# A change to a kernel

A Trainium2 kernel in raw Bass. Each change is traced through the code before it is run; then its result is given, and at the end why.

## The inputs

From the reference program:

~~~python
kernel_name = 'mk_macaron_d2_jaxref_r4_19f759'
~~~

The reference program's inputs, by name, type and shape:

~~~text
L0_attn_hidden_states: float32 [2, 2048, 256]
L0_attn_Wq: float32 [256, 256]
L0_attn_bq: float32 [256]
L0_attn_Wk: float32 [256, 256]
L0_attn_bk: float32 [256]
L0_attn_Wv: float32 [256, 256]
L0_attn_bv: float32 [256]
L0_attn_W1: float32 [256, 256]
L0_attn_b1: float32 [256]
L0_attn_W2: float32 [256, 16]
L0_attn_b2: float32 [16]
L0_ffn_wg: float32 [256, 8]
L0_ffn_W: float32 [8, 256, 256]
L0_ffn_b: float32 [8, 256]
L1_attn_W_in: float32 [256, 256]
L1_attn_b_in: float32 [256]
L1_attn_W_out: float32 [256, 256]
L1_attn_b_out: float32 [256]
L1_attn_decay: float32 []
L1_attn_mix: float32 []
L1_ffn_Wg: float32 [256, 8]
L1_ffn_bg: float32 [8]
L1_ffn_W1: float32 [8, 256, 256]
L1_ffn_b1: float32 [8, 256]
L1_ffn_W2: float32 [8, 256, 256]
L1_ffn_b2: float32 [8, 256]
~~~

## The kernel

This version passes the check below. Parts that the changes do not touch are left out, as marked.

~~~python
from collections import namedtuple
import numpy as np
import concourse.bass as bass
from concourse import mybir
ALU = mybir.AluOpType
ACT = mybir.ActivationFunctionType
AX_X = mybir.AxisListType.X
F32 = mybir.dt.float32
BF16 = mybir.dt.bfloat16
I32 = mybir.dt.int32
F32R = mybir.dt.float32r
P = 128
B, S = 2, 2048
D = 256
KD = D // P
T = B * S
NT = T // P
TB = S // P
E = 8
CAP = T // E
NJ0 = T // P
NJ1 = 40
RW = D + 3
REGION = T + P
SPARE = E * REGION
GROUP = 8
NG = NT // GROUP
CUTS = ((0, 4), (4, 8), (8, 16), (16, 24), (24, 32))
H = 16
DH = D // H
BANK = 512
# ... lines 32 to 34 left out
VC = 2 * DH + 2
# ... lines 36 to 39 left out
RING_X = 5
# ... lines 41 to 44 left out
LN_HALF = ((0, 4), (4, 12), (12, 16))
# ... lines 46 to 50 left out
class Steps:
    def __init__(self, eng, sem):
        self.eng, self.sem, self.n = eng, sem, 0
    def mark(self, ins):
        ins.then_inc(self.sem, 1)
        self.n += 1
        return self.n
    def until(self, n):
        self.eng.wait_ge(self.sem, n)
    def step(self, ins):
        self.until(self.mark(ins))
class Area:
    def __init__(self, nc, stage, at):
        self.nc, self.stage, self.at = nc, stage, at
    def take(self, name, shape, dt=F32):
        size = {F32: 4, F32R: 4, I32: 4, BF16: 2}[dt] * int(np.prod(shape[1:]))
        self.at = (self.at + 31) // 32 * 32
        t = self.nc.alloc_sbuf_tensor_at(self.stage + name, shape, dt, offset=self.at)
        self.at += size
        return t
def cut_of(t):
    return next(i for i, (lo, hi) in enumerate(CUTS) if lo <= t < hi)
def tiles_of(ap):
    return ap.rearrange("(t p) d -> p t d", p=P)
SEMS = (
# ... lines 76 to 84 stand in the diff
    "zq zk zq_stored vmm val ztr nkt u_made held hi rest mid third held_parts "
    "qb_in0 qb_in1 sign_d sign_a acc sum nf n2 ctx "
    "mix_in scal mix_xn mix_turned mix_xt mix_zero mix_edge mix_old mix_inp mix_h mix_ht mix_state mix_o mix_tmp mix_x"
).split()
Sems = namedtuple("Sems", SEMS)
def plan(nc, a, out):
    k = Names()
    k.nc, k.a, k.out = nc, a, out
    k.s = Sems(*[nc.alloc_semaphore(n) for n in SEMS])
    k.vs = Steps(nc.vector, k.s.dve_step)
# ... lines 95 to 107 stand in the diff
    k.XTR = m.take("normed_T", [P, 3, 2, KD, P])
    k.LNR = k.XTR[:, :, :, :, :].rearrange("p r i k c -> p r i (k c)")
    k.STATS = m.take("ln_stats", [P, 8, 6])
    k.MV = m.take("ln_mean_var", [P, NT, 2])
    k.SD, k.RSTD, k.SHIFTS = (m.take(n, [P, NT]) for n in ("ln_std", "ln_rstd", "ln_shift"))
    k.LG, k.SC, k.TMP = (m.take(n, [P, E, GROUP]) for n in ("logits", "score", "route_tmp"))
    k.CHOSEN = m.take("chosen_bf", [P, E, GROUP + 1], BF16)
    k.POS = m.take("position", [P, 2, E, GROUP + 1])
# ... lines 116 to 121 stand in the diff
    k.TJ = m.take("tile_f", [P, 4, NJ1])
    k.EXI = m.take("tile_columns", [P, NJ1], I32)
    k.ROWI = m.take("tile_row", [P, NJ1], I32)
    k.PADI = m.take("pad_rows", [P, E], I32)
    k.PAD = m.take("pad_source", [P, RW - 1 + E])
# ... lines 127 to 131 left out
    k.REV = m.take("rank_of_expert", [P, E])
# ... lines 133 to 140 left out
    k.bank = [nc.alloc_psum_tensor(f"bank{i}", [P, BANK], F32) for i in range(8)]
    stages = m.at
    k.top0 = plan_moe0(Area(nc, "a_", stages), True)
    plan_attention(k, Area(nc, "b_", stages))
    w = Area(nc, "", stages)
# ... lines 146 to 154 stand in the diff
    return k
def plan_moe0(m, first):
    t = Names()
# ... lines 158 to 174 stand in the diff
def plan_attention(k, m):
    t = k.at = Names()
    xn = k.XN[:, :, :].rearrange("p t d -> p (t d)")
    t.XT = [xn[:, 0:KD * S].rearrange("p (k n) -> p k n", k=KD)]
    at = KD * S
    t.QTM, t.KTM, t.NKT = (xn[:, at + i * TB * H:at + (i + 1) * TB * H].rearrange("p (t h) -> p t h", t=TB) for i in range(3))
# ... lines 181 to 227 left out
def dve_add(k, stage, t):
    nc, s = k.nc, k.s
# ... lines 230 to 236 stand in the diff
    nc, s = k.nc, k.s
    for first in range(lo, hi, 8):
        chunk = range(first, min(first + 8, hi))
        marks = []
        for t in chunk:
            if stage == "route0":
                if t in [c[0] for c in CUTS]:
# ... lines 244 to 262 left out
def act_deviation(k, n, lo, hi):
    k.nc.scalar.wait_ge(k.s.stat, n + 1)
    k.nc.scalar.activation(k.SD[:, lo:hi], k.MV[:, lo:hi, 1], ACT.Sqrt, bias=k.EPS[:, 0:1]).then_inc(k.s.std, 1)
def dve_scale(k, n, lo, hi):
# ... lines 267 to 269 left out
    nc.vector.scalar_tensor_tensor(out=k.SHIFTS[:, lo:hi], in0=k.MV[:, lo:hi, 0], scalar=-1.0, in1=k.RSTD[:, lo:hi],
                                   op0=ALU.mult, op1=ALU.mult).then_inc(k.s.scale, 1)
# ... lines 272 to 275 left out
def pe_route(k, r):
    nc, s = k.nc, k.s
    pairs, at, g0 = NT // 2, r * NT // 2, r * NG
# ... lines 279 to 282 left out
    for n in range(pairs + LAG + 2):
        if n < pairs:
            nc.tensor.wait_ge(s.xn, r * NT + 2 * n + 2)
            if n >= 3:
                nc.tensor.wait_ge(s.xtr, at + n - 2)
# ... lines 288 to 291 left out
            ins.then_inc(s.turned, 1)
        p = n - LAG - 1
        if 0 <= p < pairs:
            nc.tensor.wait_ge(s.xtr, at + p + 1)
            if p >= 2:
                nc.tensor.wait_ge(s.lt, at + p - 1)
# ... lines 298 to 301 left out
            ins.then_inc(s.logit, 1)
        p = n - LAG - 2
        if 0 <= p < pairs:
            g = 2 * p // GROUP
            nc.tensor.wait_ge(s.lt, at + p + 1)
            if 2 * p % GROUP == 0 and g >= 2:
                nc.tensor.wait_ge(s.pos, g0 + g - 1)
# ... lines 309 to 312 left out
            ins.then_inc(s.lgt, 1)
            if 2 * (p + 1) % GROUP == 0:
                before = k.bank[5][:, 0:E * (GROUP + 1)].rearrange("p (e t) -> p e t", e=E)
                nc.tensor.wait_ge(s.chosen, g0 + g + 1)
# ... lines 317 to 320 left out
                ins.then_inc(s.counted, 1)
def act_route(k, r):
    nc, s = k.nc, k.s
    stage, n0 = f"route{r}", LN_BASE[f"route{r}"]
    pairs, at = NT // 2, r * NT // 2
# ... lines 326 to 328 left out
    for n in range(pairs + LAG + 2):
        for t in (2 * n, 2 * n + 1) if n < pairs else ():
# ... lines 331 to 335 left out
            act_normalise(k, t, k.XN[:, t, 0:D]).then_inc(s.xn, 1)
        p = n - LAG
        if 0 <= p < pairs:
            nc.scalar.wait_ge(s.turned, at + p + 1)
            if p >= 3:
                nc.scalar.wait_ge(s.logit, at + p - 2)
            nc.scalar.activation(k.XTR[:, p % 3, :, :, :].rearrange("p i k c -> p (i k c)"), k.bank[p % 3][:, :],
                                 ACT.Copy).then_inc(s.xtr, 1)
        p = n - LAG - 2
        if 0 <= p < pairs:
            nc.scalar.wait_ge(s.logit, at + p + 1)
            if p >= 3:
                nc.scalar.wait_ge(s.lgt, at + p - 2)
            if p == 0 and r:
                nc.scalar.wait_ge(s.stage_end, 5 * (0, 2, 3, 5)[r])
            nc.scalar.activation(k.LT[r][:, p % 3, :], k.bank[3 + p % 2][0:E, 0:2 * P], ACT.Copy).then_inc(s.lt, 1)
    if r < 2:
        nc.scalar.wait_ge(s.gaps, NG * (r + 1))
        nc.scalar.activation(k.GAPS[:, :, :], k.GAPS[:, :, :], ACT.Exp).then_inc(s.exps, 1)
def dve_route(k, r):
    nc, s = k.nc, k.s
    stage, n0 = f"route{r}", LN_BASE[f"route{r}"]
    pairs = NT // 2
# ... lines 359 to 373 left out
    if r < 2:
        nc.vector.wait_ge(s.exps, r + 1)
        k.vs.step(nc.vector.tensor_reduce(k.r_den[:, :], k.GAPS[:, :, :], AX_X, ALU.add))
        k.vs.step(nc.vector.reciprocal(k.r_gate[:, :], k.r_den[:, :]))
# ... lines 378 to 387 stand in the diff
    by_tile = lambda ap: ap.rearrange("p e t -> p t e")
    over_e = lambda ap: ap[:, lo:hi].unsqueeze(1).broadcast_to([P, E, GROUP])
    over_t = lambda ap, n=GROUP: ap.unsqueeze(2).broadcast_to([P, E, n])
    lg = k.bank[6 + g % 2][:, 0:GROUP * E].rearrange("p (t e) -> p e t", e=E)
    nc.vector.wait_ge(s.lgt, r * NT // 2 + (g + 1) * GROUP // 2)
    if r >= 2:
        step(nc.vector.tensor_tensor(k.LG[:, :, :], lg, over_t(k.BG1[:, :]), ALU.add))
# ... lines 395 to 399 left out
    nc.vector.tensor_tensor(k.CHOSEN[:, :, 0:GROUP], k.SC[:, :, :], over_e(k.r_rank), ALU.is_equal).then_inc(s.chosen, 1)
    nc.vector.wait_ge(s.chosen, r * NG + g + 1)
    if r < 2:
        nc.vector.tensor_tensor(k.GAPS[:, lo:hi, :].rearrange("p t e -> p e t"), lg, over_e(k.r_max),
                                ALU.subtract).then_inc(s.gaps, 1)
    start = k.POS[:, (g - 1) % 2, :, GROUP] if g else k.REGCOL[:, :]
    pos = k.POS[:, g % 2, :, :]
    before = k.bank[5][:, 0:E * (GROUP + 1)].rearrange("p (e t) -> p e t", e=E)
    nc.vector.wait_ge(s.counted, r * NG + g + 1)
    nc.vector.tensor_tensor(pos, before, over_t(start, GROUP + 1), ALU.add).then_inc(s.pos, 1)
    nc.vector.wait_ge(s.pos, r * NG + g + 1)
    if r >= 2 and g == NG - 1:
        nc.vector.tensor_copy(k.PADI[:, :], pos[:, :, GROUP]).then_inc(s.pads_from, 1)
    step(nc.vector.tensor_tensor(k.TMP[:, :, :], k.CHOSEN[:, :, 0:GROUP], pos[:, :, 0:GROUP], ALU.mult))
    step(nc.vector.tensor_reduce(k.r_slot[:, lo:hi], by_tile(k.TMP[:, :, :]), AX_X, ALU.add))
    nc.vector.tensor_copy(k.SLOT[:, lo:hi], k.r_slot[:, lo:hi]).then_inc(s.slot, 1)
def dve_tables(k):
    nc, s, step = k.nc, k.s, k.vs.step
    over_j = lambda ap: ap.unsqueeze(1).broadcast_to([P, NJ1, E])
    tile_j = k.JCOL[:, :].unsqueeze(2).broadcast_to([P, NJ1, E])
    CE, LE, TJ = k.CE, k.LE, k.TJ
    cnt = CE[:, 3, :]
# ... lines 422 to 432 left out
    step(nc.vector.tensor_tensor(CE[:, 3, :], CE[:, 3, :], k.REGCOL[:, :], ALU.add))
    step(nc.vector.tensor_tensor(LE[:, 2, :, :], over_j(CE[:, 2, :]), tile_j, ALU.is_le))
    step(nc.vector.tensor_tensor(LE[:, 0, :, :], LE[:, 2, :, :], LE[:, 1, :, :], ALU.subtract))
    step(nc.vector.tensor_reduce(TJ[:, 1, :], LE[:, 0, :, :], AX_X, ALU.add))
    step(nc.vector.tensor_tensor(LE[:, 2, :, :], LE[:, 0, :, :], over_j(CE[:, 3, :]), ALU.mult))
    step(nc.vector.tensor_reduce(TJ[:, 2, :], LE[:, 2, :, :], AX_X, ALU.add))
    step(nc.vector.tensor_tensor(TJ[:, 3, :], k.JROW[:, 0, :], k.JROW[:, 1, :], ALU.subtract))
# ... lines 440 to 466 stand in the diff
        nc.sync.wait_ge(s.stage_end, 5 * 2)
    for c in range(KD):
# ... lines 469 to 487 stand in the diff
            layer, c = divmod(n // 3, KD)
            if n // 3:
                nc.sync.wait_ge(s.raw_in, 16 * (n // 3))
            nc.sync.dma_start(k.w_raw[layer, c].rearrange("p (e f) -> p e f", e=E),
# ... lines 492 to 521 stand in the diff
    pairs, at = NJ0 // 2, r * NJ0 // 2
    for n in range(-1, pairs):
        j = n + 1
        if j < pairs:
            nc.tensor.wait_ge(xs_in[j % RING_X], xs_count(r, j))
            if j >= 3:
                nc.tensor.wait_ge(s.xst, at + j - 2)
# ... lines 529 to 532 left out
            ins.then_inc(s.xs_turned, 1)
        if n >= 0:
            e = 2 * n // (CAP // P)
            if n == 0:
                nc.tensor.wait_ge(s.w0_in, 48 * (r + 1))
            nc.tensor.wait_ge(s.xst, at + n + 1)
            if n >= 3:
                nc.tensor.wait_ge(s.ys, at + n - 2)
# ... lines 541 to 544 left out
            ins.then_inc(s.expert, 1)
def xs_count(m, j):
    before = 16 * sum(len(range(j % RING_X, NJ0 // 2, RING_X)) for _ in range(min(m, 2)))
    before += 32 * sum(len(range(j % RING_X, NJ1 // 2, RING_X)) for _ in range(max(m - 2, 0)))
    return before + (16 if m < 2 else 32) * (j // RING_X + 1)
def act_moe0(k, r):
    nc, s, t = k.nc, k.s, k.top0[r]
    pairs, at = NJ0 // 2, r * NJ0 // 2
    for n in range(-1, pairs):
        j = n + 1
        if j < pairs:
            nc.scalar.wait_ge(s.xs_turned, at + j + 1)
            if j >= 3:
                nc.scalar.wait_ge(s.expert, at + j - 2)
            nc.scalar.activation(t.XST[:, j % 3, :, :, :].rearrange("p i k c -> p (i k c)"), k.bank[j % 3][:, :],
                                 ACT.Copy).then_inc(s.xst, 1)
        if r == 1 and n > 1 and n % 3 == 1 and n // 3 - 1 < 2 * KD:
            part = n // 3 - 1
            layer, c = divmod(part, KD)
            nc.scalar.wait_ge(s.raw_in, 16 * (part + 1))
# ... lines 565 to 577 stand in the diff
            part = n // 3 - 1
            layer, c = divmod(part, KD)
            nc.vector.wait_ge(s.split_hi, part + 1)
# ... lines 581 to 589 stand in the diff
            for i in range(3):
                ins = nc.gpsimd.tensor_copy(k.BIAS3[:, n, i, :], k.BIAS[:, n, :])
                if i == 2:
                    ins.then_inc(s.bias_split, 1)
# ... lines 594 to 634 stand in the diff
    pairs, at = NJ1 // 2, m * NJ1 // 2
    column = {}
    nc.tensor.wait_ge(s.split_lo, 2 * KD)
    nc.tensor.wait_ge(s.bparts_in, 32)
    nc.tensor.wait_ge(s.tables, m + 1)
    for n in range(pairs + 4):
        j = n - 4
        if 0 <= j < pairs:
            nc.tensor.wait_ge(s.m_hlo, at + j + 1)
            if j >= 2:
                nc.tensor.wait_ge(s.m_ys, at + j - 1)
# ... lines 646 to 668 left out
        if 0 <= j < pairs:
            nc.tensor.wait_ge(xs_in[j % RING_X], xs_count(m + 2, j))
# ... lines 671 to 676 left out
            ins.then_inc(s.m_turned, 1)
def pe_layer(k, bank, SRC, layer, j, column):
    nc, r = k.nc, j % 3
    for i in range(2):
        where = bass.ds(column[2 * j + i], D)
# ... lines 682 to 690 left out
def act_moe1(k, m):
    nc, s, t = k.nc, k.s, k.top1[m]
    pairs, at = NJ1 // 2, m * NJ1 // 2
    nc.scalar.wait_ge(s.stage_end, 5 * (3, 5)[m])
    for n in range(pairs + 4):
# ... lines 696 to 710 left out
        if 0 <= j < pairs:
            nc.scalar.wait_ge(s.m_turned, at + j + 1)
# ... lines 713 to 716 left out
def dve_moe1(k, m):
    nc, s, t = k.nc, k.s, k.top1[m]
    xs_in = (s.xs_in0, s.xs_in1, s.xs_in2, s.xs_in3, s.xs_in4)
    back = (s.back0, s.back1, s.back2)
    pairs, at = NJ1 // 2, m * NJ1 // 2
    nc.vector.wait_ge(s.stage_end, 5 * (3, 5)[m])
    for n in range(pairs + 4):
        j = n - 4
# ... lines 725 to 732 stand in the diff
                    xs = t.XS[:, j % RING_X, i, :]
                    mark = k.vs.mark(nc.vector.tensor_scalar(ys[:, i, :], xs[:, 0:D], xs[:, D + 2:D + 3], xs[:, D + 1:D + 2],
                                                             ALU.mult, ALU.add))
                k.vs.until(mark)
                nc.vector.wait_ge(s.m_second, at + j + 1)
                nc.vector.scalar_tensor_tensor(out=ys, in0=bank[:, :].rearrange("p (i d) -> p i d", i=2), scalar=0.5, in1=ys,
                                               op0=ALU.mult, op1=ALU.add).then_inc(s.m_ys, 1)
            else:
                nc.vector.wait_ge(s.m_second, at + j + 1)
                nc.vector.tensor_copy(ys.rearrange("p i d -> p (i d)"), bank[:, :]).then_inc(s.m_ys, 1)
        j = n - 3
        if 0 <= j < pairs:
            hi, lo = (t.HT[:, side, j % 3, :, :, :].rearrange("p i k c -> p (i k c)") for side in range(2))
            nc.vector.wait_ge(s.m_hhi, at + j + 1)
            nc.vector.tensor_tensor(lo, k.bank[4 + j % 2][:, :], hi.bitcast(F32), ALU.subtract).then_inc(s.m_hlo, 1)
        j = n - 1
        if 0 <= j < pairs:
            hi, lo = (t.XST[:, side, j % 3, :, :, :].rearrange("p i k c -> p (i k c)") for side in range(2))
            nc.vector.wait_ge(s.m_hi, at + j + 1)
# ... lines 752 to 765 stand in the diff
    for n in ("wq", "wk", "wv", "wp1"):
        nc.sync.dma_start(t.W[n], a[n].rearrange("(k p) n -> p k n", p=P)).then_inc(s.att_in, 16)
# ... lines 768 to 771 left out
    for batch in range(B):
        if batch:
            nc.sync.wait_ge(s.ctx, batch * H)
        for n, name in enumerate(("bq", "bk")):
# ... lines 776 to 783 stand in the diff
                nc.sync.wait_ge(s.zq_stored, 16 * (batch + 1))
                nc.sync.wait_ge(s.ztr, 2 * batch + 2)
# ... lines 786 to 799 left out
    batch, at = divmod(2 * pair * P, S)
# ... lines 801 to 817 left out
    for batch in range(B):
# ... lines 819 to 821 left out
def pe_prepare(k, batch):
# ... lines 823 to 827 left out
    else:
        nc.tensor.wait_ge(s.sum, 4 * (H * batch - 1))
    nc.tensor.wait_ge(s.at_xt, TB // 2 * (batch + 1))
    for q in range(2):
# ... lines 832 to 844 left out
        if q == 0:
            nc.tensor.wait_ge(s.mb, batch + 1)
            if batch:
                nc.tensor.wait_ge(s.sum, 4 * H * batch)
# ... lines 849 to 852 left out
    for n in range(steps + 2):
        if n < steps:
# ... lines 855 to 857 left out
            for half in range(2):
                if n:
                    nc.tensor.wait_ge(s.rows, rows0 + 2 * (n - 1) + half + 1)
                for j in range(2):
                    row = t.HM[:, q, 4 * ch + 2 * half + j, :, :].rearrange("p l d -> p (l d)")
# ... lines 863 to 867 left out
        if 0 <= i < steps:
            nc.tensor.wait_ge(s.rows, rows0 + 2 * i + 2)
# ... lines 870 to 881 left out
        if 0 <= i < steps:
            nc.tensor.wait_ge(s.gt, hid0 + 2 * i + 2)
            if i == 0:
                nc.tensor.wait_ge(s.row, batch + 1)
# ... lines 886 to 910 left out
def pe_head(k, batch, h):
# ... lines 912 to 918 left out
    if hh >= 2:
        nc.tensor.wait_ge(s.sum, 4 * (hh - 1))
# ... lines 921 to 933 left out
def act_attention(k):
# ... lines 935 to 952 left out
    n1, first = n0 + len(LN_HALF), TB // 2
# ... lines 954 to 964 left out
    for batch in range(B):
# ... lines 966 to 969 left out
def act_prepare(k, batch):
# ... lines 971 to 989 left out
    for g in range(TB // 4):
        u, rows = value_rows(t, g)
        nc.scalar.wait_ge(s.u_made, 4 * batch + g + 1)
        for n in range(2):
            nc.scalar.activation(rows(n, 0), u[n], ACT.Copy).then_inc(s.hi, 1)
        for n in range(2):
            nc.scalar.wait_ge(s.rest, 8 * batch + 2 * g + n + 1)
            nc.scalar.activation(rows(n, 1), u[n], ACT.Copy).then_inc(s.mid, 1)
def value_rows(t, g):
    u = [t.U[:, g % 2, 2 * n:2 * n + 2, :, :].rearrange("p t h c -> p (t h) c") for n in range(2)]
    rows = lambda n, part: t.VOP[:, 4 * g + 2 * n:4 * g + 2 * n + 2, :, part * VC:(part + 1) * VC].rearrange("p t h c -> p (t h) c")
# ... lines 1001 to 1027 left out
    for batch in range(B):
# ... lines 1029 to 1040 left out
def dve_prepare(k, batch):
    nc, s, t, step = k.nc, k.s, k.at, k.vs.step
# ... lines 1043 to 1065 left out
    for n in range(steps + 2):
        if n < steps:
            for half in range(2):
                hi, lo = (t.PT[:, n % 2, side, :, half * 2 * P:(half + 1) * 2 * P] for side in range(2))
# ... lines 1070 to 1100 left out
    for g in range(TB // 4):
        u, rows = value_rows(t, g)
# ... lines 1103 to 1132 left out
def dve_sign(k, hh, kt):
# ... lines 1134 to 1141 left out
    nc.vector.tensor_scalar(t.SG[:, g % RING, :], t.QB[:, hh % 2, :], t.KTM[:, kt, hh % H:hh % H + 1], 2.0, ALU.is_gt,
                            ALU.mult).then_inc(s.sign_d, 1)
def dve_sum(k, hh, c):
# ... lines 1145 to 1149 left out
    nc.vector.tensor_reduce(t.A[:, hh % 2, QPB * c:QPB * (c + 1), :],
                            k.bank[4 * (hh % 2) + c][:, 0:QPB * VP].rearrange("p (i n c) -> p i c n", i=QPB, n=3), AX_X,
                            ALU.add).then_inc(s.sum, 1)
# ... lines 1153 to 1158 left out
def pool_attention(k):
    nc, s, t = k.nc, k.s, k.at
    nc.gpsimd.wait_ge(s.stage_end, 5)
    for batch in range(B):
        if batch:
            nc.gpsimd.wait_ge(s.held_parts, batch)
        else:
            nc.gpsimd.wait_ge(s.added, ADD_BASE["attn"] + NT)
# ... lines 1167 to 1187 left out
def pool_context(k, batch, h):
    nc, s, t, step = k.nc, k.s, k.at, k.ps.step
    hh = batch * H + h
    r, q = hh % 2, t.QTM[:, :, h]
    nc.gpsimd.wait_ge(s.sum, 4 * hh + 4)
    step(nc.gpsimd.tensor_tensor(t.N1[:, r, :], t.A[:, r, :, 2 * DH], q, ALU.mult))
    nc.gpsimd.tensor_tensor(t.N2[:, r, :], t.N1[:, r, :], t.A[:, r, :, 2 * DH + 1], ALU.subtract).then_inc(s.nf, 1)
# ... lines 1195 to 1199 left out
    nc.gpsimd.tensor_tensor(x, x, t.CT, ALU.add).then_inc(s.ctx, 1)
# ... lines 1201 to 1211 left out
NCB = S // BANK
# ... lines 1213 to 1296 left out
def dve_mixer(k):
# ... lines 1298 to 1302 left out
    for n in range(NC + 2):
# ... lines 1304 to 1311 left out
        if 0 <= c < NC:
            r = c % 2
            for m in range(KD):
                before = t.STATE[:, 1 - r, m, BANK - 1:BANK] if c % NCB else 0.0
# ... lines 1316 to 1320 left out
                nc.vector.tensor_tensor_scan(t.STATE[:, r, m, :], t.SCAL[:, 0:1].broadcast_to([P, BANK]), t.HT[:, r, m, :], before,
                                             ALU.mult, ALU.add).then_inc(s.mix_state, 1)
        c = n
        if c < NC:
# ... lines 1325 to 1329 left out
            nc.vector.scalar_tensor_tensor(out=t.INP[:, c % 2, :, :], in0=t.XT[:, c % 2, :, 1:BANK + 1], scalar=t.SCAL[:, 1:2],
                                           in1=t.OLD[:, c % 2, :, :], op0=ALU.mult, op1=ALU.add).then_inc(s.mix_inp, 1)
        c = n - 2
        if c >= 0:
            for half in range(2):
# ... lines 1335 to 1338 left out
                nc.vector.tensor_tensor(t.TMPO[:, half, :, :], k.bank[6 + half][:, :].rearrange("p (i d) -> p i d", i=2),
                                        t.BOUT[:, :].unsqueeze(1).broadcast_to([P, 2, D]), ALU.add).then_inc(s.mix_tmp, 1)
def pool_mixer(k):
    nc, s, t = k.nc, k.s, k.mx
    nc.gpsimd.wait_ge(s.mix_in, 16 * 6)
    nc.gpsimd.tensor_scalar(t.SCAL[:, 2:3], t.SCAL[:, 1:2], -1.0, 1.0, ALU.mult, ALU.add).then_inc(s.scal, 1)
    nc.gpsimd.memset(t.XT[:, 0, :, 0], 0.0).then_inc(s.mix_zero, 1)
    for o in range(NT // 2):
# ... lines 1347 to 1350 left out
        nc.gpsimd.tensor_tensor(k.X[:, 2 * o:2 * o + 2, :], k.X[:, 2 * o:2 * o + 2, :], t.TMPO[:, o % 2, :, :],
                                ALU.add).then_inc(s.mix_x, 1)
def sp_program(k):
    nc, s, a = k.nc, k.s, k.a
    for sem, (lo, hi) in zip((s.x_in0, s.x_in1, s.x_in2, s.x_in3, s.x_in4), CUTS):
        nc.sync.dma_start(k.X[:, lo:hi, :], tiles_of(a["x"])[:, lo:hi, :]).then_inc(sem, 16)
    for n in range(2):
        nc.sync.dma_start(k.WG[n][:, :, :], a[f"wg{n}"].rearrange("(k p) e -> p k e", p=P)).then_inc(s.gates_in, 16)
    nc.sync.dma_start(k.BG1[:, :], a["bg1"].partition_broadcast(P)).then_inc(s.gates_in, 16)
    for n, name in enumerate(("b1", "b2")):
# ... lines 1361 to 1371 stand in the diff
    sp_moe1(k, 0)
    nc.sync.nop().then_inc(s.stage_end, 1)
# ... lines 1374 to 1381 stand in the diff
    pe_moe0(k, 0)
    nc.tensor.drain().then_inc(s.stage_end, 1)
# ... lines 1384 to 1429 left out
def pool_program(k):
    nc, s = k.nc, k.s
    io = lambda ap, pat, base, cm: nc.gpsimd.iota(ap, pattern=pat, base=base, channel_multiplier=cm,
                                                  allow_small_or_imprecise_dtypes=True)
# ... lines 1434 to 1441 left out
    nc.gpsimd.affine_select(out=k.IDENT[:, :], in_=k.IDENT[:, :], compare_op=ALU.not_equal, fill=1.0, base=0,
                            pattern=[[-1, P]], channel_multiplier=1)
    nc.gpsimd.affine_select(out=k.UTRI[:, :], in_=k.UTRI[:, :], compare_op=ALU.is_ge, fill=0.0, base=-1,
                            pattern=[[1, P]], channel_multiplier=-1)
    io(k.REV[:, :], [[-1, E]], E, 0)
    io(k.M128[:, :], [[P, NT]], 0, 0)
    io(k.REGCOL[:, :], [[REGION, E]], 0, 0)
    io(k.PAD[:, D:D + E].bitcast(I32), [[P, E]], T, 1)
    io(k.JCOL[:, :], [[1, NJ1]], 0, 0)
    io(k.JROW[:, 1, :], [[P, NJ1]], SPARE - NT * P, 0)
# ... lines 1452 to 1474 stand in the diff
    pool_route(k, 3)
    pool_moe1(k, 1)
# ... lines 1477 to 1509 left out
~~~

## The check

Each version is built for the chip and then run in the instruction-level simulator with its race detector on. The run must end, and the outputs must be finite and agree with the reference within bounds. A version can fail by a data race, a semaphore race, a deadlock, NaN or inf, wrong values, a read of memory that it has not written, or a refusal by the build. The simulator fills memory that was never written with NaN and refuses most reads of bytes that still belong to an earlier tile.

## Change 1, to the kernel above

~~~diff
--- before.py
+++ after.py
@@ -76,9 +76,9 @@
     "x_in0 x_in1 x_in2 x_in3 x_in4 gates_in biases_in bias_split bias_stored consts "
     "pe_step act_step dve_step pool_step stage_end "
     "stat std scale added "
-    "xn turned xtr logit lt lgt chosen counted pos slot scattered tables pads_from padded gaps exps gate "
-    "empty_made emptied slots_empty w0_in xs_in0 xs_in1 xs_in2 xs_in3 xs_in4 xs_turned xst expert ys "
-    "back0 back1 back2 y0_zeroed empty_stored spares_stored y_in0 y_in1 y_in2 y_in3 y_in4 "
+    "xn turned xtr logit lt lgt chosen counted pos slot scattered rows_from tables pads_from padded gaps exps gate "
+    "empty_made emptied w0_in xs_in0 xs_in1 xs_in2 xs_in3 xs_in4 xs_turned xst expert ys "
+    "back0 back1 back2 stored0 stored1 stored2 spares_stored y_in0 y_in1 y_in2 y_in3 y_in4 "
     "raw_in bparts_in split_hi split_lo "
     "m_turned m_hi m_lo m_first m_hs m_hturned m_hhi m_hlo m_second m_ys "
     "att_in bqk_in at_xn at_turned at_xt w1_hi w1_lo mb proj hm mean row rows_t rows_hi rows hid gt score z zvar zstd "
@@ -95,13 +95,13 @@
     k.sc = Steps(nc.scalar, k.s.act_step)
     k.ps = Steps(nc.gpsimd, k.s.pool_step)
     dram = lambda name, rows, width: nc.dram_tensor(name, [rows, width], F32, kind="Internal").ap()
-    k.empty0 = dram("moe0_empty_slots", T, RW)
-    k.slots0 = dram("moe0_slots", SPARE, RW)
-    k.slots1 = dram("moe1_slots", SPARE + (NJ1 - NT) * P, RW)
-    k.y_rows = dram("expert_rows", T + NJ1 * P, D)
+    k.slots0 = dram("moe0_slots", SPARE, D)
+    k.slots1 = [dram("moe1_slots", SPARE + (NJ1 - NT) * P, D), dram("last_slots", SPARE + (NJ1 - NT) * P, RW)]
+    k.y0 = dram("moe0_rows", T, D)
+    k.y1 = dram("moe1_rows", NJ1 * P, D)
     k.bias_parts = nc.dram_tensor("bias_parts", [2, 3, E * D], BF16, kind="Internal").ap()
     k.zq_rows = nc.dram_tensor("q_rows", [B * H, S], F32, kind="Internal").ap()
-    k.by_slot = k.slots0.rearrange("(e r) d -> e r d", r=REGION)[:, 0:CAP, :]
+    k.by_slot = k.slots0.rearrange("(e r) d -> e r d", r=REGION)
     m = Area(nc, "", nc.sbuf_base)
     k.X = m.take("residual", [P, NT, D])
     k.XN = m.take("normed", [P, NT, RW])
@@ -116,6 +116,7 @@
     k.r_max, k.r_rank, k.r_den, k.r_gate, k.r_keep, k.r_slot = (
         m.take("r_" + n, [P, NT]) for n in ("max", "rank", "den", "gate", "keep", "slot"))
     k.SLOT = m.take("slot_of_token", [P, NT], I32)
+    k.FROM = m.take("row_of_token", [P, NT], I32)
     k.CE = m.take("tile_counts", [P, 4, E])
     k.LE = m.take("tile_cmp", [P, 3, NJ1, E])
     k.GAPS = k.LE[:, :, :, :].rearrange("p i j e -> p (i j e)")[:, 0:NT * E].rearrange("p (t e) -> p t e", t=NT)
@@ -146,9 +147,9 @@
     k.W_HI, k.W_LO = ([w.take(f"w{n + 1}_{side}", [P, KD, E * D], F32R) for n in range(2)] for side in ("hi", "lo"))
     k.B_PARTS = [w.take(f"b{n + 1}_parts", [3, E * D], BF16) for n in range(2)]
     k.top0 = [k.top0, plan_moe0(Area(nc, "c_", w.at), False)]
-    k.top1 = [plan_moe1(Area(nc, "d_", w.at))]
+    k.top1 = [plan_moe1(Area(nc, "d_", w.at), D)]
     plan_mixer(k, Area(nc, "e_", w.at))
-    k.top1.append(plan_moe1(Area(nc, "f_", w.at)))
+    k.top1.append(plan_moe1(Area(nc, "f_", w.at), RW))
     k.LT = [k.top0[0].LT, k.top0[1].LT, k.top1[0].LT, k.top1[1].LT]
     raw = k.XN[:, :, :].rearrange("p t d -> p (t d)")
     k.w_raw = {(n, c): raw[:, (KD * n + c) * E * D:(KD * n + c + 1) * E * D] for n in range(2) for c in range(KD)}
@@ -158,17 +159,17 @@
     t.LT = m.take("logits_T", [E, 3, 2 * P])
     t.WT = m.take("w0", [P, KD, E, D])
     t.BB = m.take("b0", [P, E, D])
-    t.XS = m.take("rows", [P, RING_X, 2, RW])
+    t.XS = m.take("rows", [P, RING_X, 2, D])
     t.XST = m.take("rows_T", [P, 3, 2, KD, P])
     t.YS = m.take("expert_out", [P, 3, 2, D])
-    t.EMPTY = m.take("empty", [P, NT, RW]) if first else None
+    t.EMPTY = m.take("empty", [P, NJ1 - NT, RW]) if first else None
     return t
-def plan_moe1(m):
+def plan_moe1(m, width):
     t = Names()
     t.LT = m.take("logits_T", [E, 3, 2 * P])
     t.XST = m.take("rows_T", [P, 2, 3, 2, KD, P], F32R)
     t.HT = m.take("hidden_T", [P, 2, 3, 2, KD, P], F32R)
-    t.XS = m.take("rows", [P, RING_X, 2, RW])
+    t.XS = m.take("rows", [P, RING_X, 2, width])
     t.HS = m.take("hidden", [P, 3, 2, D])
     t.YS = m.take("expert_out", [P, 3, 2, D])
     return t
@@ -230,7 +231,7 @@
     n, gate = {"attn": (1, k.r_gate[:, t:t + 1]), "route2": (2, k.r_gate[:, t:t + 1]), "mixer": (3, 0.5)}[stage]
     c = cut_of(t)
     if t == CUTS[c][0]:
-        nc.vector.wait_ge((s.y_in0, s.y_in1, s.y_in2, s.y_in3, s.y_in4)[c], 16 * n)
+        nc.vector.wait_ge((s.y_in0, s.y_in1, s.y_in2, s.y_in3, s.y_in4)[c], 16 * (CUTS[c][1] - CUTS[c][0]) * n)
     nc.vector.scalar_tensor_tensor(out=k.X[:, t, :], in0=k.XN[:, t, 0:D], scalar=gate, in1=k.X[:, t, :],
                                    op0=ALU.mult, op1=ALU.add).then_inc(s.added, 1)
 def dve_statistics(k, stage, n, lo, hi):
@@ -378,10 +379,16 @@
         k.vs.step(nc.vector.scalar_tensor_tensor(out=k.r_slot[:, :], in0=k.r_rank[:, :], scalar=float(REGION),
                                                  in1=k.r_slot[:, :], op0=ALU.mult, op1=ALU.add))
         k.vs.step(nc.vector.tensor_scalar(k.r_keep[:, :], k.r_slot[:, :], float(E * REGION + CAP), None, ALU.is_lt))
+        k.vs.step(nc.vector.tensor_scalar(k.r_slot[:, :], k.r_slot[:, :], float(E * REGION + CAP - 1), float(E * (CAP - REGION)),
+                                          ALU.min, ALU.add))
+        nc.vector.scalar_tensor_tensor(out=k.FROM[:, :], in0=k.r_rank[:, :], scalar=-float(CAP), in1=k.r_slot[:, :],
+                                       op0=ALU.mult, op1=ALU.add).then_inc(s.rows_from, 1)
         k.vs.step(nc.vector.tensor_tensor(k.r_gate[:, :], k.r_gate[:, :], k.r_keep[:, :], ALU.mult))
         k.vs.step(nc.vector.tensor_scalar(k.r_gate[:, :], k.r_gate[:, :], 0.5, None, ALU.mult))
     else:
         dve_tables(k)
+        if r == 2:
+            dve_rows_from(k)
 def dve_place(k, r, g):
     nc, s, step = k.nc, k.s, k.vs.step
     lo, hi = g * GROUP, (g + 1) * GROUP
@@ -440,27 +447,36 @@
     step(nc.vector.tensor_tensor(TJ[:, 3, :], TJ[:, 3, :], TJ[:, 1, :], ALU.mult))
     step(nc.vector.tensor_tensor(TJ[:, 3, :], TJ[:, 3, :], k.JROW[:, 1, :], ALU.add))
     nc.vector.tensor_tensor(k.ROWI[:, :], TJ[:, 3, :], TJ[:, 2, :], ALU.add).then_inc(s.tables, 1)
+def dve_rows_from(k):
+    nc, s, step = k.nc, k.s, k.vs.step
+    over_e = lambda ap: ap[:, :].unsqueeze(2).broadcast_to([P, NT, E])
+    over_t = lambda ap: ap.unsqueeze(1).broadcast_to([P, NT, E])
+    step(nc.vector.tensor_tensor(k.GAPS[:, :, :], over_e(k.r_rank), over_t(k.REV[:, :]), ALU.is_equal))
+    step(nc.vector.tensor_tensor(k.GAPS[:, :, :], k.GAPS[:, :, :], over_t(k.CE[:, 3, :]), ALU.mult))
+    step(nc.vector.tensor_reduce(k.r_keep[:, :], k.GAPS[:, :, :], AX_X, ALU.add))
+    nc.vector.tensor_tensor(k.FROM[:, :], k.r_slot[:, :], k.r_keep[:, :], ALU.subtract).then_inc(s.rows_from, 1)
 def pool_route(k, r):
     nc, s = k.nc, k.s
-    slots = k.slots0 if r < 2 else k.slots1
-    number = k.XN[:, :, D:D + 1].bitcast(I32)[:, :, 0]
+    slots = (k.slots0, k.slots0, k.slots1[0], k.slots1[1])[r]
     if r == 1:
         nc.gpsimd.wait_ge(s.stage_end, 5 * 2)
-        nc.gpsimd.wait_ge(s.slots_empty, 16)
     elif r == 2:
         nc.gpsimd.wait_ge(s.split_lo, 2 * KD)
-    k.ps.step(nc.gpsimd.iota(number, pattern=[[P, NT]], base=0, channel_multiplier=1, allow_small_or_imprecise_dtypes=True))
+    elif r == 3:
+        number = k.XN[:, :, D:D + 1].bitcast(I32)[:, :, 0]
+        k.ps.step(nc.gpsimd.iota(number, pattern=[[P, NT]], base=0, channel_multiplier=1, allow_small_or_imprecise_dtypes=True))
     if r == 0:
         nc.gpsimd.wait_ge(s.emptied, 16 * E)
     for g in range(NG):
         lo, hi = g * GROUP, (g + 1) * GROUP
         nc.gpsimd.wait_ge(s.slot, r * NG + g + 1)
         nc.gpsimd.wait_ge(s.xn, r * NT + hi)
-        nc.gpsimd.tensor_copy(k.XN[:, lo:hi, D + 1], k.MV[:, lo:hi, 0])
-        k.ps.step(nc.gpsimd.tensor_copy(k.XN[:, lo:hi, D + 2], k.SD[:, lo:hi]))
+        if r == 3:
+            nc.gpsimd.tensor_copy(k.XN[:, lo:hi, D + 1], k.MV[:, lo:hi, 0])
+            k.ps.step(nc.gpsimd.tensor_copy(k.XN[:, lo:hi, D + 2], k.SD[:, lo:hi]))
         for t in range(lo, hi):
             nc.gpsimd.indirect_dma_start(out=slots, out_offset=bass.IndirectOffsetOnAxis(ap=k.SLOT[:, t:t + 1], axis=0),
-                                         in_=k.XN[:, t, :], in_offset=None).then_inc(s.scattered, 16)
+                                         in_=k.XN[:, t, 0:RW if r == 3 else D], in_offset=None).then_inc(s.scattered, 16)
 def sp_moe0(k, r):
     nc, s, t = k.nc, k.s, k.top0[r]
     if r:
@@ -469,19 +485,21 @@
         nc.sync.dma_start(t.WT[:, c, :, :], k.a["w0t"][:, c * P:(c + 1) * P, :].rearrange("e p f -> p e f")).then_inc(s.w0_in, 16)
     nc.sync.dma_start(t.BB[:, :, :], k.a["b0"].partition_broadcast(P)).then_inc(s.w0_in, 16)
     if r == 0:
-        nc.sync.dma_start(tiles_of(k.y_rows[0:T, :]), t.EMPTY[:, :, 0:D]).then_inc(s.y0_zeroed, 16)
         for n in range(2):
             nc.sync.wait_ge(s.bias_split, n + 1)
             nc.sync.dma_start(k.bias_parts[n].rearrange("i (p c) -> p i c", p=P), k.BIAS3[:, n, :, :]).then_inc(s.bias_stored, 16)
     nc.sync.wait_ge(s.scattered, 16 * NT * (r + 1))
     xs_in = (s.xs_in0, s.xs_in1, s.xs_in2, s.xs_in3, s.xs_in4)
-    back = (s.back0, s.back1, s.back2)
-    pairs = NJ0 // 2
-    for n in range(-3, pairs):
-        j = n + 3
+    stored = (s.stored0, s.stored1, s.stored2)
+    pairs, at = NJ0 // 2, r * NJ0 // 2
+    for n in range(-RING_X, pairs):
+        if n >= 0:
+            nc.sync.wait_ge(s.ys, at + n + 1)
+            nc.sync.dma_start(tiles_of(k.y0[2 * n * P:2 * (n + 1) * P, :]), t.YS[:, n % 3, :, :]).then_inc(stored[n % 3], 16)
+        j = n + RING_X
         if j < pairs:
             if j >= RING_X:
-                nc.sync.wait_ge(back[(j - RING_X) % 3], back_count(r, j - RING_X))
+                nc.sync.wait_ge(s.xs_turned, at + j - RING_X + 1)
             e, row = 2 * j * P // CAP, 2 * j * P % CAP
             nc.sync.dma_start(t.XS[:, j % RING_X, :, :], tiles_of(k.by_slot[e, row:row + 2 * P, :])).then_inc(xs_in[j % RING_X], 16)
         if r == 1 and n >= 0 and n % 3 == 1 and n // 3 < 2 * KD:
@@ -492,30 +510,26 @@
                               k.a["w1" if layer == 0 else "w2"][:, c * P:(c + 1) * P, :].rearrange("e p f -> p e f")).then_inc(s.raw_in, 16)
             if c == 0:
                 nc.sync.dma_start(k.B_PARTS[layer][:, :], k.bias_parts[layer]).then_inc(s.bparts_in, 16)
-        if r == 0 and n >= 0 and n % 2:
-            cut = slice(n // 2 * NT * 2 // pairs, (n // 2 + 1) * NT * 2 // pairs)
-            nc.sync.dma_start(tiles_of(k.empty0)[:, cut, :], t.EMPTY[:, cut, :]).then_inc(s.empty_stored, 16)
-            if n == 1:
-                nc.sync.dma_start(tiles_of(k.slots1[SPARE:SPARE + (NJ1 - NT) * P, :]),
-                                  t.EMPTY[:, E:E + NJ1 - NT, :]).then_inc(s.spares_stored, 16)
-    sp_rows_back(k, r)
+        if r == 0 and n in (1, 2):
+            spares = tiles_of(k.slots1[n - 1][SPARE:SPARE + (NJ1 - NT) * P, :])
+            nc.sync.dma_start(spares, t.EMPTY[:, :, 0:(D, RW)[n - 1]]).then_inc(s.spares_stored, 16)
     if r == 0:
-        nc.sync.wait_ge(s.empty_stored, 16 * (pairs // 2))
-        nc.sync.wait_ge(s.spares_stored, 16)
+        nc.sync.wait_ge(s.spares_stored, 32)
         nc.sync.wait_ge(s.bias_stored, 32)
-def back_count(m, j):
-    before = sum(len(range(j % 3, n // 2, 3)) for n in (NJ0, NJ0, NJ1, NJ1)[:m])
-    return 32 * (before + j // 3 + 1)
-def back_all(m):
-    return [back_count(m, max(j for j in range((NJ0, NJ0, NJ1, NJ1)[m] // 2) if j % 3 == i)) for i in range(3)]
-def sp_rows_back(k, m):
+def stored_count(m, j):
+    return 16 * (sum(len(range(j % 3, (NJ0, NJ0, NJ1)[i] // 2, 3)) for i in range(m)) + j // 3 + 1)
+def back_count(j):
+    return 32 * (j // 3 + 1)
+def pool_rows_back(k, m, rows, where):
     nc, s = k.nc, k.s
-    for sem, n in zip((s.back0, s.back1, s.back2), back_all(m)):
-        nc.sync.wait_ge(sem, n)
+    for i, sem in enumerate((s.stored0, s.stored1, s.stored2)):
+        nc.gpsimd.wait_ge(sem, stored_count(m, max(j for j in range((NJ0, NJ0, NJ1)[m] // 2) if j % 3 == i)))
     if m == 1:
-        nc.sync.wait_ge(s.split_lo, 2 * KD)
+        nc.gpsimd.wait_ge(s.split_lo, 2 * KD)
     for sem, (lo, hi) in zip((s.y_in0, s.y_in1, s.y_in2, s.y_in3, s.y_in4), CUTS):
-        nc.sync.dma_start(k.XN[:, lo:hi, 0:D], tiles_of(k.y_rows[lo * P:hi * P, :])).then_inc(sem, 16)
+        for t in range(lo, hi):
+            nc.gpsimd.indirect_dma_start(out=k.XN[:, t, 0:D], out_offset=None, in_=rows,
+                                         in_offset=bass.IndirectOffsetOnAxis(ap=where[:, t:t + 1], axis=0)).then_inc(sem, 16)
 def pe_moe0(k, r):
     nc, s, t = k.nc, k.s, k.top0[r]
     xs_in = (s.xs_in0, s.xs_in1, s.xs_in2, s.xs_in3, s.xs_in4)
@@ -565,13 +579,13 @@
             nc.scalar.activation(k.W_HI[layer][:, c, :], k.w_raw[layer, c], ACT.Copy).then_inc(s.split_hi, 1)
 def dve_moe0(k, r):
     nc, s, t = k.nc, k.s, k.top0[r]
-    back = (s.back0, s.back1, s.back2)
+    stored = (s.stored0, s.stored1, s.stored2)
     pairs, at = NJ0 // 2, r * NJ0 // 2
     nc.vector.wait_ge(s.w0_in, 48 * (r + 1))
     for n in range(pairs):
         nc.vector.wait_ge(s.expert, at + n + 1)
         if n >= 3:
-            nc.vector.wait_ge(back[n % 3], back_count(r, n - 3))
+            nc.vector.wait_ge(stored[n % 3], stored_count(r, n - 3))
         nc.vector.tensor_tensor(t.YS[:, n % 3, :, :], k.bank[3 + n % 3][:, :].rearrange("p (i f) -> p i f", i=2),
                                 t.BB[:, 2 * n // (CAP // P), :].unsqueeze(1).broadcast_to([P, 2, D]), ALU.add).then_inc(s.ys, 1)
         if r == 1 and n > 1 and n % 3 == 1 and n // 3 - 1 < 2 * KD:
@@ -581,9 +595,7 @@
             nc.vector.tensor_tensor(k.W_LO[layer][:, c, :], k.w_raw[layer, c], k.W_HI[layer][:, c, :].bitcast(F32),
                                     ALU.subtract).then_inc(s.split_lo, 1)
 def pool_moe0(k, r):
-    nc, s, t = k.nc, k.s, k.top0[r]
-    xs_in = (s.xs_in0, s.xs_in1, s.xs_in2, s.xs_in3, s.xs_in4)
-    pairs, at = NJ0 // 2, r * NJ0 // 2
+    nc, s = k.nc, k.s
     if r == 0:
         nc.gpsimd.wait_ge(s.biases_in, 32)
         for n in range(2):
@@ -594,41 +606,34 @@
                     continue
                 k.ps.step(ins)
                 k.ps.step(nc.gpsimd.tensor_tensor(k.BIAS[:, n, :], k.BIAS[:, n, :], k.BIAS3[:, n, i, :], ALU.subtract))
-        nc.gpsimd.wait_ge(s.y0_zeroed, 16)
-    else:
-        for sem in (s.y_in0, s.y_in1, s.y_in2, s.y_in3, s.y_in4):
-            nc.gpsimd.wait_ge(sem, 16)
-    for n in range(pairs):
-        nc.gpsimd.wait_ge(xs_in[n % RING_X], xs_count(r, n))
-        nc.gpsimd.wait_ge(s.ys, at + n + 1)
-        pool_rows_back(k, t, n, k.y_rows)
-def pool_rows_back(k, t, n, to):
-    nc, s = k.nc, k.s
-    back = (s.back0, s.back1, s.back2)
-    for i in range(2):
-        nc.gpsimd.indirect_dma_start(
-            out=to, out_offset=bass.IndirectOffsetOnAxis(ap=t.XS[:, n % RING_X, i, D:D + 1].bitcast(I32), axis=0),
-            in_=t.YS[:, n % 3, i, :], in_offset=None).then_inc(back[n % 3], 16)
+    nc.gpsimd.wait_ge(s.rows_from, r + 1)
+    pool_rows_back(k, r, k.y0, k.FROM)
 def sp_moe1(k, m):
     nc, s, t = k.nc, k.s, k.top1[m]
     xs_in = (s.xs_in0, s.xs_in1, s.xs_in2, s.xs_in3, s.xs_in4)
     back = (s.back0, s.back1, s.back2)
+    pairs, at = NJ1 // 2, m * NJ1 // 2
     nc.sync.wait_ge(s.pads_from, m + 1)
     for e in range(E):
         row = nc.sync.value_load(k.PADI[0:1, e:e + 1], min_val=0, max_val=SPARE - P)
-        nc.sync.dma_start(k.slots1[bass.ds(row, P), :], k.PAD[:, e:e + RW]).then_inc(s.padded, 16)
+        nc.sync.dma_start(k.slots1[m][bass.ds(row, P), :], k.PAD[:, e * m:e * m + (D, RW)[m]]).then_inc(s.padded, 16)
     nc.sync.wait_ge(s.tables, m + 1)
     nc.sync.wait_ge(s.scattered, 16 * NT * (m + 3))
     nc.sync.wait_ge(s.padded, 16 * E * (m + 1))
     nc.sync.wait_ge(s.stage_end, 5 * (3, 5)[m])
-    for j in range(NJ1 // 2):
-        if j >= RING_X:
-            nc.sync.wait_ge(back[(j - RING_X) % 3], back_count(m + 2, j - RING_X))
-        for i in range(2):
-            row = nc.sync.value_load(k.ROWI[0:1, 2 * j + i:2 * j + i + 1], min_val=0, max_val=SPARE + (NJ1 - NT - 1) * P)
-            nc.sync.dma_start(t.XS[:, j % RING_X, i, :], k.slots1[bass.ds(row, P), :]).then_inc(xs_in[j % RING_X], 16)
-    if m == 0:
-        sp_rows_back(k, 2)
+    for n in range(-RING_X, pairs):
+        if m == 0 and n >= 0:
+            nc.sync.wait_ge(s.m_ys, n + 1)
+            nc.sync.dma_start(tiles_of(k.y1[2 * n * P:2 * (n + 1) * P, :]), t.YS[:, n % 3, :, :]).then_inc((s.stored0, s.stored1, s.stored2)[n % 3], 16)
+        j = n + RING_X
+        if j < pairs:
+            if j >= RING_X and m == 0:
+                nc.sync.wait_ge(s.m_turned, j - RING_X + 1)
+            elif j >= RING_X:
+                nc.sync.wait_ge(back[(j - RING_X) % 3], back_count(j - RING_X))
+            for i in range(2):
+                row = nc.sync.value_load(k.ROWI[0:1, 2 * j + i:2 * j + i + 1], min_val=0, max_val=SPARE + (NJ1 - NT - 1) * P)
+                nc.sync.dma_start(t.XS[:, j % RING_X, i, :], k.slots1[m][bass.ds(row, P), :]).then_inc(xs_in[j % RING_X], 16)
 def pe_moe1(k, m):
     nc, s, t = k.nc, k.s, k.top1[m]
     xs_in = (s.xs_in0, s.xs_in1, s.xs_in2, s.xs_in3, s.xs_in4)
@@ -725,8 +730,10 @@
         if 0 <= j < pairs:
             ys = t.YS[:, j % 3, :, :]
             bank = k.bank[6 + j % 2]
-            if j >= 3:
-                nc.vector.wait_ge(back[j % 3], back_count(m + 2, j - 3))
+            if j >= 3 and m == 0:
+                nc.vector.wait_ge((s.stored0, s.stored1, s.stored2)[j % 3], stored_count(2, j - 3))
+            elif j >= 3:
+                nc.vector.wait_ge(back[j % 3], back_count(j - 3))
             if m == 1:
                 nc.vector.wait_ge(xs_in[j % RING_X], xs_count(m + 2, j))
                 for i in range(2):
@@ -752,14 +759,19 @@
             nc.vector.tensor_tensor(lo, k.bank[j % 2][:, :], hi.bitcast(F32), ALU.subtract).then_inc(s.m_lo, 1)
 def pool_moe1(k, m):
     nc, s, t = k.nc, k.s, k.top1[m]
+    if m == 0:
+        nc.gpsimd.wait_ge(s.rows_from, 3)
+        pool_rows_back(k, 2, k.y1, k.FROM)
+        return
     xs_in = (s.xs_in0, s.xs_in1, s.xs_in2, s.xs_in3, s.xs_in4)
-    pairs, at = NJ1 // 2, m * NJ1 // 2
-    for sem in (s.y_in0, s.y_in1, s.y_in2, s.y_in3, s.y_in4):
-        nc.gpsimd.wait_ge(sem, 32)
-    for n in range(pairs):
-        nc.gpsimd.wait_ge(xs_in[n % RING_X], xs_count(m + 2, n))
-        nc.gpsimd.wait_ge(s.m_ys, at + n + 1)
-        pool_rows_back(k, t, n, k.out if m else k.y_rows)
+    back = (s.back0, s.back1, s.back2)
+    for n in range(NJ1 // 2):
+        nc.gpsimd.wait_ge(xs_in[n % RING_X], xs_count(3, n))
+        nc.gpsimd.wait_ge(s.m_ys, NJ1 // 2 + n + 1)
+        for i in range(2):
+            nc.gpsimd.indirect_dma_start(
+                out=k.out, out_offset=bass.IndirectOffsetOnAxis(ap=t.XS[:, n % RING_X, i, D:D + 1].bitcast(I32), axis=0),
+                in_=t.YS[:, n % 3, i, :], in_offset=None).then_inc(back[n % 3], 16)
 def sp_attention(k):
     nc, s, t, a = k.nc, k.s, k.at, k.a
     nc.sync.wait_ge(s.stage_end, 5)
@@ -776,8 +788,6 @@
             nc.sync.dma_start(t.BQK[:, n, :], a[name].partition_broadcast(P)).then_inc(s.bqk_in, 16)
         nc.sync.wait_ge(s.zq, batch + 1)
         nc.sync.dma_start(k.zq_rows[batch * H:(batch + 1) * H, :], t.Z[:, 0, :]).then_inc(s.zq_stored, 16)
-        if batch == 0:
-            nc.sync.dma_start(k.by_slot, k.empty0.rearrange("(e r) d -> e r d", e=E)).then_inc(s.slots_empty, 16)
         for h in range(H):
             hh = batch * H + h
             if h == 0:
@@ -1361,11 +1371,10 @@
         nc.sync.dma_start(k.BIAS[:, n, :], a[name].rearrange("o (p c) -> p (o c)", p=P)).then_inc(s.biases_in, 16)
     nc.sync.wait_ge(s.empty_made, 1)
     for e in range(E):
-        nc.sync.dma_start(tiles_of(k.by_slot[e]), k.top0[0].EMPTY[:, e * CAP // P:(e + 1) * CAP // P, :]).then_inc(s.emptied, 16)
+        nc.sync.dma_start(tiles_of(k.by_slot[e, 0:CAP, :]), k.top0[0].EMPTY[:, 0:CAP // P, 0:D]).then_inc(s.emptied, 16)
     sp_moe0(k, 0)
     nc.sync.nop().then_inc(s.stage_end, 1)
     sp_attention(k)
-    nc.sync.wait_ge(s.slots_empty, 16)
     nc.sync.nop().then_inc(s.stage_end, 1)
     sp_moe0(k, 1)
     nc.sync.nop().then_inc(s.stage_end, 1)
@@ -1374,8 +1383,8 @@
     sp_mixer(k)
     nc.sync.nop().then_inc(s.stage_end, 1)
     sp_moe1(k, 1)
-    for sem, n in zip((s.back0, s.back1, s.back2), back_all(3)):
-        nc.sync.wait_ge(sem, n)
+    for i, sem in enumerate((s.back0, s.back1, s.back2)):
+        nc.sync.wait_ge(sem, back_count(max(j for j in range(NJ1 // 2) if j % 3 == i)))
 def pe_program(k):
     nc, s = k.nc, k.s
     pe_route(k, 0)
@@ -1452,23 +1461,17 @@
     io(k.JROW[:, 0, :], [[P, NJ1]], 0, 0).then_inc(s.consts, 1)
     EMPTY = k.top0[0].EMPTY
     k.ps.step(nc.gpsimd.memset(EMPTY[:, :, :], 0.0))
-    io(EMPTY[:, :, D:D + 1].bitcast(I32)[:, :, 0], [[P, NT]], T, 1).then_inc(s.empty_made, 1)
+    io(EMPTY[:, :, D:D + 1].bitcast(I32)[:, :, 0], [[P, NJ1 - NT]], T + E * P, 1).then_inc(s.empty_made, 1)
     pool_route(k, 0)
     pool_moe0(k, 0)
-    for sem, n in zip((s.back0, s.back1, s.back2), back_all(0)):
-        nc.gpsimd.wait_ge(sem, n)
     nc.gpsimd.drain().then_inc(s.stage_end, 1)
     pool_attention(k)
     nc.gpsimd.drain().then_inc(s.stage_end, 1)
     pool_route(k, 1)
     pool_moe0(k, 1)
-    for sem, n in zip((s.back0, s.back1, s.back2), back_all(1)):
-        nc.gpsimd.wait_ge(sem, n)
     nc.gpsimd.drain().then_inc(s.stage_end, 1)
     pool_route(k, 2)
     pool_moe1(k, 0)
-    for sem, n in zip((s.back0, s.back1, s.back2), back_all(2)):
-        nc.gpsimd.wait_ge(sem, n)
     nc.gpsimd.drain().then_inc(s.stage_end, 1)
     pool_mixer(k)
     nc.gpsimd.drain().then_inc(s.stage_end, 1)
~~~

### Trace

1. The diff, in order.
- SEMS: `slots_empty`, `y0_zeroed`, `empty_stored` leave; `rows_from`, `stored0..2` enter (net +1).
- DRAM: `slots0` narrows to D; `slots1` becomes two tensors (D, RW); `y_rows` splits into `y0` [4096, 256] and `y1` [5120, 256]; `empty0` goes; `by_slot` keeps all rows.
- SBUF: `FROM` (128 B per partition) is new; `XS` narrows to D except in `top1[1]`; `EMPTY` shrinks from 32 to 8 tiles.
- `dve_add`: wait becomes 16·(tiles of the cut)·n.
- `dve_route`, `dve_rows_from`: compute `FROM`, reusing `GAPS`, `r_keep`, `r_slot`.
- `pool_route`: columns D..D+2 only at r = 3; no `slots_empty` wait.
- `sp_moe0`, `sp_moe1`: contiguous stores from `YS`; new XS release waits.
- `pool_rows_back`: now 32 gathers into `XN`; old scatter stays only for the last stage.
- `dve_moe0`, `dve_moe1`, `sp_attention`, `sp_program`, `pool_program`: matching waits; re-emptying removed.

2. FROM for r < 2. `REGCOL` is REGION·e and `REV` starts at E, so the `r_rank` of expert e is E−e, and the placed slot is REGION·e + pos. The existing line adds rank·REGION: E·REGION + pos = 33792 + pos. The new line takes min with 33792+511 and adds 8·(512−4224) = −29696: 4096 + min(pos, 511). Subtracting 512·(8−e) leaves 512·e + min(pos, 511). `sp_moe0` loads pair j from e = 256j // 512, row 256j % 512, and stores pair n at rows 256n of `y0`. So row 512e+pos is exactly that token. All values are below 2^24, exact in fp32. `r_keep` is taken before the min, so a dropped token still has gate 0 and gathers a finite row.

3. Does `FROM` match `y1` at r = 2? `ROWI` is j·P + CE[3][e] for a used tile, and must equal REGION·e + (j−start)·P to address that expert's tiles; hence CE[3] = REGION·e − start·P at the end of `dve_tables`. Lines 422-432 are left out, but the printed tail fixes this. `r_slot − CE[3]` = start·P + pos, and SP stores pair n = tiles 2n, 2n+1 at rows 256n. The row agrees. For r = 2 `r_slot` is not rescaled, since that block is under `r < 2`. `GAPS` aliases the first 256 of LE's elements; LE's last reader is a stepped reduce on the same queue. Each dependent instruction is a `step`; the Trainium skill warns that same-engine read-after-write needs a semaphore, and the steps supply it. `r_gate` is untouched.

4. Operand legality. The DVE takes fp32 inputs and writes int32, as `ROWI` and `SLOT` do. The two immediates are fp32. The gathers go from the Pool queue, DRAM to SBUF, with a [P, 1] int32 column: indirect on GPSIMD, as the Trainium skill's DMA page requires. No PSUM is touched.

5. Are all slot rows finite in round 1 without re-emptying? At start eight stores of `EMPTY[:, 0:4, 0:D]` fill rows 0..511 of each region, and `pool_route(0)` waits `emptied` at 128 before scattering. Round 1 leaves old rows from round 0 in unused slots: finite, and only rows named by `FROM` reach `XN`. A clipped row is multiplied by 0. Round 1 scatters wait `stage_end` 10, after round 0's loads were consumed by PE. No NaN, no race.

6. moe0 ring. n runs −5..15. Trips −5..−1 load j = 0..4. At n = 0 SP waits `ys` at+1, stores pair 0 on stored0, then waits `xs_turned` at+1 and loads j = 5 into slot 0. Could SP starve PE? For `ys` n+1, PE needs at most the turn of pair n+1; loads through n+4 are already issued. At n = 10 SP waits ys 11 and loads j = 15. At n = 15 only the store remains. DVE at n = 3 waits stored0 16·1 (round 0), issued after ys 1. No cycle. Once `xs_turned` fires, does anything else read XS? The Pool index read is gone and the columns with it. Closed by `wait_ge(s.xs_turned, at + j - RING_X + 1)`.

7. Raw weights in round 1. SP loads parts at n = 1, 4, 7, 10; DVE splits at n = 4, 7, 10, 13. DVE at 4 waits `split_hi` 1, ACT waits `raw_in` 16, issued at SP's n = 1 after ys 2 of that round. No cycle. These overwrite `XN`, whose scatters SP already waited for.

8. Stored counts. Round 0 has 6, 5, 5 stores on the three semaphores. Pool's end waits are 96, 80, 80; round 1: 192, 160, 160; m = 2 (20 pairs: 7, 7, 6): 304, 272, 256. Store n+3 on a semaphore follows ys n+3, whose DVE instruction waited for store n, so one store per semaphore is in flight. The skill's warning about shared semaphores does not bite. SP ends round 0 without waiting for its stores, but Pool does before its `stage_end`, so `YS` cannot be overlaid early.

9. Gathers. Cut 0: 4 DMAs, wait 64·n; cut 2: 8 DMAs, wait 128·n. Several share a semaphore, but only the total is awaited, so full data has landed. Can round n+1's increments meet round n's wait? They follow `stored`, which follows DVE's `ys`, issued after DVE's earlier `y_in` waits. `FROM` rewriting in rounds 1 and 2 comes after DVE itself waited for every cut in `attn` and `route2`. `XN` consumers go through `y_in` and then `added`. The m = 1 gathers wait `split_lo` 4, so raw bytes are finished with.

10. moe1, m = 0. Preload j = 0..4; at n SP waits `m_ys` n+1, which needs PE's iteration n+4, hence XS at most n+4, already loaded. Last loads at n = 14 (j = 19); n = 15..19 store only. DVE at j = 3 waits stored0 at 16·(12+1) = 208, the first store of this stage. XS release is `m_turned`; DVE reads XS only under `m == 1`. PE lines 646-668 are left out.

11. moe1, m = 1. `back` now counts from 0: pair 5 waits back0 at 32·1, the scatter of pair 0. Pool waits `m_ys` 21+n and xs_count(3, n). The final waits are 32·7, 32·7, 32·6, matching 20 pairs.

12. Columns and pads. For m = 0 the pad is `PAD[:, 0:D]`; for m = 1 `PAD[:, e:e+RW]`, at most 7+259 = 266, the width of PAD. The `EMPTY` iota gives T+8·128+128i+p, the same out rows as tiles 8..15 had. `spares_stored` 32 covers both stores before `EMPTY` is overlaid. At r = 3 the iota writes column D and the copies D+1, D+2 before each scatter of width RW; narrower scatters match their D-wide tensors.

13. Removed waits. `y0_zeroed` guarded zeros that no longer exist, since every `y0` row is stored; `slots_empty` and `empty_stored` go with their DMAs. SBUF growth is 128 B, against about 24 KiB saved in `EMPTY`.

14. No fault stands. The riskiest new access is the gather from `y0`/`y1` into `XN`; it is closed by the three `stored` waits, `split_lo`, and the per-cut `y_in` totals. The remaining doubt is in the left-out lines of PE and the tables. The forecast is a pass.

Verdict before the run: it passes the check (chance of passing: 88 in 100).

### Result

The version passed the check. It also gave the right result on a Trainium2 chip.

## Why change 1 passed

A near version produced NaN or inf:

~~~text
NonfiniteError: moe0_slots has 3584 nan elements, 5.46875%
~~~

From that version to this one (the hunks that bear on the fault; 14 others are left out):

~~~diff
--- before.py
+++ after.py
@@ -78,6 +78,6 @@
     "stat std scale added "
     "xn turned xtr logit lt lgt chosen counted pos slot scattered rows_from tables pads_from padded gaps exps gate "
-    "empty_made w0_in xs_in0 xs_in1 xs_in2 xs_in3 xs_in4 xs_turned xst expert ys "
-    "back0 back1 back2 spares_stored y_in0 y_in1 y_in2 y_in3 y_in4 "
+    "empty_made emptied w0_in xs_in0 xs_in1 xs_in2 xs_in3 xs_in4 xs_turned xst expert ys "
+    "back0 back1 back2 stored0 stored1 stored2 spares_stored y_in0 y_in1 y_in2 y_in3 y_in4 "
     "raw_in bparts_in split_hi split_lo "
     "m_turned m_hi m_lo m_first m_hs m_hturned m_hhi m_hlo m_second m_ys "
@@ -456,4 +466,6 @@
         number = k.XN[:, :, D:D + 1].bitcast(I32)[:, :, 0]
         k.ps.step(nc.gpsimd.iota(number, pattern=[[P, NT]], base=0, channel_multiplier=1, allow_small_or_imprecise_dtypes=True))
+    if r == 0:
+        nc.gpsimd.wait_ge(s.emptied, 16 * E)
     for g in range(NG):
         lo, hi = g * GROUP, (g + 1) * GROUP
@@ -1362,4 +1370,7 @@
     for n, name in enumerate(("b1", "b2")):
         nc.sync.dma_start(k.BIAS[:, n, :], a[name].rearrange("o (p c) -> p (o c)", p=P)).then_inc(s.biases_in, 16)
+    nc.sync.wait_ge(s.empty_made, 1)
+    for e in range(E):
+        nc.sync.dma_start(tiles_of(k.by_slot[e, 0:CAP, :]), k.top0[0].EMPTY[:, 0:CAP // P, 0:D]).then_inc(s.emptied, 16)
     sp_moe0(k, 0)
     nc.sync.nop().then_inc(s.stage_end, 1)
~~~

The place most likely to break was the slot load in `sp_moe0`. Each pair reads 256 whole rows of `k.by_slot[e, row:row + 2 * P, :]`, whether or not tokens fill them. An expert with fewer than 512 tokens leaves rows that no scatter of round 0 writes.

In the passing version eight stores of `EMPTY[:, 0:CAP // P, 0:D]` zero rows 0..511 of every region. `nc.gpsimd.wait_ge(s.emptied, 16 * E)` holds the scatters until they land, so a late zero cannot erase a token. SP waits for `scattered` before loading. Round 1 may keep round 0's rows, which are finite and not selected by `FROM`.

The near version lacked the `emptied` stores and the wait. Its message names `moe0_slots`: 3584 NaN at 5.46875% makes 65536 elements, which is 256 × 256, one pair load. The 3584 are 14 whole rows of 256; that they are unfilled slots of one expert is likely, since no expert is named.

The rule that never-written memory is NaN comes from the check's statement, and the message agrees. No run of the near version on a chip is shown.

The trace in hindsight. The forecast was right. Step 5 decided it: eight stores fill rows 0..511 of each region, Pool waits `emptied` at 128, and round 1 inherits finite rows.



The recounts agree: 96, 80, 80 and then 304, 272, 256 for `stored`; 208 for the first wait of the last gathered stage; 266 for the pad width.

Step 3 takes the meaning of `CE[3]` from the printed tail of `dve_tables`, its start being left out. Step 10 rests partly on left-out PE lines for when rows are turned. The pass, with a right result on the chip, settles both doubts for these inputs.

To carry over. When a change drops or narrows the initial fill of a DRAM buffer that is scattered into by token and loaded as whole blocks, check that every row of each block is written before its first load, and that the fill is ordered before the scatters.
